# A change to a kernel

A Trainium2 kernel in raw Bass. Each change is traced through the code before it is run; then its result is given, and at the end why.

## The inputs

From the reference program:

~~~python
kernel_name = 'mk_decoder_postln_d2_seqx_r8_d26d7b'
~~~

The reference program's inputs, by name, type and shape:

~~~text
x: float32 [8, 256, 256]
ctx_2048: float32 [8, 64, 256]
L0_attn_in_proj_w: float32 [10272, 256]
L0_attn_conv_w: float32 [6144, 1, 4]
L0_attn_conv_b: float32 [6144]
L0_attn_dt_bias: float32 [32]
L0_attn_A_log: float32 [32]
L0_attn_D: float32 [32]
L0_attn_norm_w: float32 [4096]
L0_attn_out_proj_w: float32 [256, 4096]
L0_xattn_Wq: float32 [256, 256]
L0_xattn_bq: float32 [256]
L0_xattn_Wkv: float32 [256, 512]
L0_xattn_bkv: float32 [512]
L0_xattn_Wp: float32 [256, 256]
L0_xattn_bp: float32 [256]
L0_ffn_gate_w: float32 [704, 256]
L0_ffn_up_w: float32 [704, 256]
L0_ffn_down_w: float32 [256, 704]
L0_ffn_gate_s: float32 [704]
L0_ffn_up_s: float32 [704]
L0_ffn_down_s: float32 [256]
L1_attn_w_norm: float32 [256]
L1_attn_w_qkv: float32 [384, 256]
L1_attn_w_out: float32 [256, 256]
L1_xattn_Wq: float32 [256, 256]
L1_xattn_Wk: float32 [256, 256]
L1_xattn_Wv: float32 [256, 256]
L1_ffn_gate_w: float32 [64, 256]
L1_ffn_w_gate_up: float32 [64, 352, 256]
L1_ffn_w_down: float32 [64, 256, 176]
L1_ffn_ws_gate_up: float32 [704, 256]
L1_ffn_ws_down: float32 [256, 352]
~~~

## The kernel

This version passes the check below. Parts that the changes do not touch are left out, as marked.

~~~python
from contextlib import ExitStack
import numpy as np
import concourse.bass as bass
import concourse.mybir as mybir
F32 = mybir.dt.float32
BF16 = mybir.dt.bfloat16
ALU = mybir.AluOpType
ACT = mybir.ActivationFunctionType
AX = mybir.AxisListType
P = 128
E = 256
KE = E // P
B, S = 8, 256
T = B * S
NT = T // P
TPB = S // P
LN_EPS = 1e-5
LEAD = B + 1
H, HP, N, G, CK = 32, 128, 128, 8, 4
I = H * HP
HG = H // G
# ... lines 22 to 27 stand in the diff
class Resident:
    def __init__(self, nc, ctx):
        def sb(name, shape, dt):
            return ctx.enter_context(nc.sbuf_tensor(name, shape, dt))
        self.x = sb("x_rows", [P, NT, E], F32)
        self.xT = sb("x_cols", [P, KE, T], F32)
# ... lines 34 to 44 left out
def after(eng, sem, count):
    if count > 0:
        eng.wait_ge(sem, count)
def clear(nc, sems):
    with nc.Block() as block:
        @block.gpsimd
        def _(pool):
            for one in sems:
                pool.sem_clear(one)
def forget(pool, r):
    for one in r.spent:
        pool.sem_clear(one)
    r.spent.clear()
def setup_stage(nc, a, r):
    with ExitStack() as ctx, ExitStack() as ctx2:
# ... lines 60 to 64 left out
        def _(sp):
            sp.dma_start(r.xT[:], a["xT"].rearrange("(k p) t -> p k t", p=P)).then_inc(loaded, 16)
# ... lines 67 to 86 left out
def mamba_stage(nc, a, r):
    with ExitStack() as ctx:
        def sb(name, shape, dt=F32):
            return ctx.enter_context(nc.sbuf_tensor(name, shape, dt))
        def sem(name):
# ... lines 92 to 98 stand in the diff
            mamba_heads(nc, a, r, half, cum_rows, dtc, cb)
def mamba_dt(nc, a, r, cum_rows, dtc):
    with ExitStack() as ctx, ExitStack() as ctx2:
        ctx.callback(lambda: clear(nc, sems))
        def sb(name, shape, dt=F32):
            return ctx.enter_context(nc.sbuf_tensor(name, shape, dt))
        sems = []
        def sem(name):
            sems.append(ctx.enter_context(nc.semaphore(name)))
            return sems[-1]
        wdt = sb("wdt", [P, KE, H])
        hpar = sb("hpar", [H, 2])
        aneg = sb("aneg", [H, 1])
        raw = sb("dt_raw", [H, T])
        mag = sb("dt_mag", [H, T])
        both = sb("dt_cum", [2 * H, T])
        ones = sb("dt_ones", [H, S])
        ps = [ctx.enter_context(nc.psum_tensor(f"ps_dt{i}", [P, 512], F32)) for i in range(4)]
        pt = [ctx.enter_context(nc.psum_tensor(f"ps_dtt{i}", [P, 8, 2 * H], F32)) for i in range(2)]
        loaded = sem("dt_loaded")
        prodq = sem("dt_product")
        biased = sem("dt_biased")
        adt = sem("dt_adt")
# ... lines 122 to 127 stand in the diff
        @block.sync
        def _(sp):
            sp.dma_start(wdt[:], a["w_dt"].rearrange("(k p) h -> p k h", p=P)).then_inc(loaded, 16)
            sp.dma_start(hpar[:], a["dt_par"]).then_inc(loaded, 16)
            sp.wait_ge(summed, 1)
            sp.dma_start(cum_rows, both[H:2 * H, :]).then_inc(stored, 16)
            sp.wait_ge(stored, 16)
        @block.tensor
        def _(pe):
            pe.wait_ge(loaded, 32)
            for c in range(4):
                for k in range(KE):
                    mm = pe.matmul(ps[c][0:H, :], wdt[:, k, :], r.xT[:, k, c * 512:(c + 1) * 512],
# ... lines 141 to 146 stand in the diff
            mm.then_inc(turned, 1)
        @block.scalar
        def _(act):
            act.wait_ge(loaded, 32)
            act.activation(aneg[:], hpar[:, 1:2], ACT.Exp).then_inc(acted, 1)
            act.wait_ge(biased, 1)
# ... lines 153 to 158 stand in the diff
            dve.wait_ge(prodq, 1)
            for c in range(4):
                dve.tensor_scalar(raw[:, c * 512:(c + 1) * 512], ps[c][0:H, :], hpar[:, 0:1], None, ALU.add)
            dve.drain()
            dve.scalar_tensor_tensor(out=mag[:], in0=raw[:], scalar=-1.0, in1=raw[:],
                                     op0=ALU.mult, op1=ALU.max).then_inc(biased, 1)
            dve.wait_ge(softp, 1)
            dve.scalar_tensor_tensor(out=both[0:H, :], in0=raw[:], scalar=0.0, in1=mag[:],
                                     op0=ALU.max, op1=ALU.add)
# ... lines 168 to 173 stand in the diff
                                            0.0, ALU.mult, ALU.add)
# ... lines 175 to 182 stand in the diff
            dve.drain()
        ins = dve.scalar_tensor_tensor(out=out[:, :, back:S], in0=src[:, :, 0:S - back],
# ... lines 185 to 187 left out
class Pair:
    def __init__(self, g2, at):
        self.pg, self.q = divmod(at, B // 2)
        self.g2, self.g = g2, g2 * 2 + self.pg
        self.n, self.par = g2 * B + at, at % 2
def pair_turns(eng, slot, ahead):
    def turn(g2, at, last):
        g2, at = (g2, at) if at < B else (g2 + 1, at - B)
        return Pair(g2, at)
    def groups(g2, last):
        for at in range(B):
# ... lines 199 to 204 left out
def mamba_bc(nc, a, r, half, cb):
    with ExitStack() as ctx, ExitStack() as ctx2:
        ctx.callback(lambda: clear(nc, sems))
        def sb(name, shape, dt=F32):
            return ctx.enter_context(nc.sbuf_tensor(f"b{half}_{name}", shape, dt))
        sems = []
        def sem(name):
            sems.append(ctx.enter_context(nc.semaphore(f"b{half}_{name}")))
            return sems[-1]
# ... lines 214 to 231 left out
        def rows(s, u):
# ... lines 233 to 237 left out
        def _(sp):
            with sp.Fori(0, GH // 2) as g2:
                for pg in range(2):
                    sp.wait_ge(crossed, LEAD + (g2 * 2 + pg - 1) * (B // 2))
                    sp.dma_start(w[pg][:], a["w_bc"][half * GH + g2 * 2 + pg]).then_inc(loaded[pg], 16)
                    sp.dma_start(par[pg][:], a["bc_par"][half * GH + g2 * 2 + pg]).then_inc(loaded[pg], 16)
        @block.gpsimd
        def _(pool):
# ... lines 246 to 251 left out
            def slot(s):
                pool.wait_ge(kept, LEAD + s[0].n + 1)
                for u in range(2):
                    pool.tensor_tensor(rows(s[0], u), rows(s[0], u), mask[:], ALU.mult)
            pair_turns(pool, slot, 0)
        @block.tensor
        def _(pe):
# ... lines 259 to 276 left out
            def slot(s):
                if s[2]:
                    project(s[2])
                if s[0]:
                    cross(s[0])
            pair_turns(pe, slot, AHEAD)
        @block.scalar
        def _(act):
            for sm in (tapped, silued, kept):
                act.drain().then_inc(sm, LEAD)
            def tap(s):
                loads(act, s)
                act.wait_ge(silued, LEAD + (s.n - 1) * BC)
                for c in range(BC):
                    act.wait_ge(projected, LEAD + s.n * BC + c + 1)
                    act.activation(pre[s.par][c][:], ps[s.par][c][:], ACT.Identity,
                                   bias=par[s.pg][:, c, CK:CK + 1], scale=par[s.pg][:, c, CK - 1:CK]).then_inc(tapped, 1)
            def silu(s):
                act.wait_ge(crossed, LEAD + s.n - 1)
                for c in range(BC):
                    act.wait_ge(convolved, LEAD + s.n * BC + c + 1)
                    act.activation(bc[s.par][c][:], pre[s.par][c][:], ACT.Silu).then_inc(silued, 1)
# ... lines 299 to 303 left out
            def slot(s):
                if s[2]:
                    tap(s[2])
                if s[0]:
                    keep(s[0])
                if s[1]:
                    silu(s[1])
            pair_turns(act, slot, AHEAD)
        @block.vector
        def _(dve):
            dve.drain().then_inc(convolved, LEAD)
            def slot(s):
                s = s[0]
                loads(dve, s)
                for c in range(BC):
                    dve.wait_ge(tapped, LEAD + s.n * BC + c + 1)
                    conv_taps(dve, pre[s.par][c], ps[s.par][c], par[s.pg][:, c, :], 0, None).then_inc(convolved, 1)
# ... lines 321 to 326 left out
        self.two, self.vb = divmod(self.p, 2)
STEPS = [Step(n) for n in range(GH * NP)]
def head_slots(first, last, body):
    for k in range(first, len(STEPS) * HG + last):
        body(k)
def at_head(h):
    return (STEPS[h // HG], h % HG, h) if 0 <= h < len(STEPS) * HG else None
def mamba_heads(nc, a, r, half, cum_rows, dtc, cb):
    with ExitStack() as ctx, ExitStack() as ctx2:
        ctx.callback(lambda: clear(nc, sems))
        def sb(name, shape, dt=F32):
            return ctx.enter_context(nc.sbuf_tensor(f"h{half}_{name}", shape, dt))
        def psum(name, shape):
            return ctx.enter_context(nc.psum_tensor(f"h{half}_{name}", shape, F32))
        sems = []
        def sem(name):
            sems.append(ctx.enter_context(nc.semaphore(f"h{half}_{name}")))
            return sems[-1]
        XG = 2
        TW = 2 * TPB
        w_in = [sb(f"w{i}", [P, KE, HG, XG, HP], F32) for i in range(2)]
        w_out = [sb(f"wo{i}", [P, HG, E]) for i in range(2)]
# ... lines 349 to 356 stand in the diff
        halves = sb("halves", [P, HG])
        tz = [sb(f"tz{i}", [P, 2 * S]) for i in range(2)]
        tx = [sb(f"tx{i}", [P, 2 * S]) for i in range(2)]
        xt = [sb(f"xt{i}", [P, TW, HP]) for i in range(2)]
        mix = [sb(f"mix{i}", [P, 2, TRI]) for i in range(2)]
        y = sb("y", [P, 2 * S])
        hh = [sb(f"h{i}", [P, 2 * S]) for i in range(HG)]
        sq = [sb(f"sq{i}", [P, 2 * S]) for i in range(2)]
        sqs = [sb(f"sqs{i}", [P, 2 * S]) for i in range(2)]
        var = sb("var", [P, TW])
        rstd = sb("rstd", [P, TW])
        px = [psum(f"px{i}", [P, 2, S]) for i in range(2)]
        pz = psum("pz", [P, 2 * S])
        pxt = psum("pxt", [P, TW, HP])
        py = psum("py", [P, 2, S])
        po = [psum(f"po{i}", [P, TPB, E]) for i in range(2)]
        pss = psum("pss", [P, 512])
        loaded = [sem(f"loaded{i}") for i in range(2)]
# ... lines 375 to 381 stand in the diff
        tapped = sem("tapped")
        gated = sem("gated")
# ... lines 384 to 388 left out
        weighed = sem("weighed")
        matched = sem("matched")
# ... lines 391 to 395 left out
        outed = sem("outed")
# ... lines 397 to 400 left out
        def slot(parts, k):
            for ahead, part in parts:
                if at_head(k + ahead):
                    part(*at_head(k + ahead))
        @block.sync
        def _(sp):
            def group(s):
                pg = s.pg
                after(sp, added, (s.g - 1) * NP)
                g = s.g * 2 + half
                sp.dma_start(w_in[pg][:], a["w_xg"][g]).then_inc(loaded[pg], 16)
                sp.dma_start(w_out[pg][:], a["w_out"][g]).then_inc(loaded[pg], 16)
# ... lines 413 to 419 stand in the diff
                if s.p == 0:
                    group(s)
                cum(s)
            sp.wait_ge(added, len(STEPS))
        @block.gpsimd
        def _(pool):
            pool.memset(halves[:], 0.5)
            pool.drain()
            def group(s):
                pg = s.pg
                pool.wait_ge(loaded[pg], (s.g2 + 1) * 64)
# ... lines 431 to 463 stand in the diff
            def project(s, j, h):
                if s.p == 0 and j == 0:
                    pe.wait_ge(loaded[s.pg], (s.g2 + 1) * 64)
                after(pe, convolved, h - 1)
                for k in range(KE):
                    mm = pe.matmul(px[j % 2][:].rearrange("p u l -> p (u l)"), w_in[s.pg][:, k, j, 0, :],
                                   r.xT[:, k, s.p * 2 * S:(s.p + 1) * 2 * S], start=(k == 0), stop=(k == KE - 1))
                mm.then_inc(projected, 1)
                after(pe, opened, h)
                for k in range(KE):
                    mm = pe.matmul(pz[:], w_in[s.pg][:, k, j, 1, :], r.xT[:, k, s.p * 2 * S:(s.p + 1) * 2 * S],
                                   start=(k == 0), stop=(k == KE - 1))
                mm.then_inc(gprojected, 1)
            def scan(s, j, h):
                pe.wait_ge(weighed, h + 1)
                pe.wait_ge(matched, h + 1)
# ... lines 480 to 490 left out
            def out(s, j, h):
                pe.wait_ge(finished, h + 1)
                if j == 0:
                    after(pe, added, s.n)
                    pe.wait_ge(scaled, s.g + 1)
                for t in range(TW):
                    mm = pe.matmul(po[t // TPB][:, t % TPB, :], hh[j][:, t * P:(t + 1) * P], w_out[s.pg][:, j, :],
                                   start=(j == 0 and t % TPB == 0), stop=(j == HG - 1), skip_group_check=True)
                mm.then_inc(outed, 1)
                if j == HG - 1:
                    pe.wait_ge(totalled, (s.n + 1) * (HG - 1))
                    after(pe, vared, s.n)
                    for t in range(TW):
                        mm = pe.matmul(pss[:, t:t + 1], sqs[s.vb][:, t * P:(t + 1) * P], r.ones[:, 0:1], start=True, stop=True)
                    mm.then_inc(pooled, 1)
            parts = ((3, project), (1, scan), (2, turn), (-1, out))
            head_slots(-3, 1, lambda k: slot(parts, k))
# ... lines 508 to 515 stand in the diff
                    after(act, pooled, s.n - 1)
                    act.activation(sqs[s.vb][:], hh[j][:], ACT.Square).then_inc(squared, 1)
                else:
                    after(act, totalled, s.n * (HG - 1) + (0, 0, -1, 1)[j])
                    act.activation(sq[j % 2][:], hh[j][:], ACT.Square).then_inc(squared, 1)
            def activate(s, j, h):
# ... lines 522 to 525 left out
                act.activation(pre[j % 2][:], px[j % 2][:], ACT.Identity,
                               bias=par[s.pg][:, j, CK:CK + 1], scale=par[s.pg][:, j, CK - 1:CK]).then_inc(tapped, 1)
                act.wait_ge(gprojected, h + 1)
                after(act, opened, h - 1)
                act.activation(tz[j % 2][:], pz[:], ACT.Tanh, scale=0.5).then_inc(gated, 1)
# ... lines 531 to 539 stand in the diff
            parts = ((2, decays), (0, square), (3, activate), (2, weigh), (3, tanh))
            head_slots(-3, 0, lambda k: slot(parts, k))
# ... lines 542 to 551 stand in the diff
                dve.wait_ge(tapped, h + 1)
                conv_taps(dve, pre[j % 2], px[j % 2], par[s.pg][:, j, :], 0, None).then_inc(convolved, 1)
            def open_(s, j, h):
                dve.wait_ge(gated, h + 1)
# ... lines 556 to 561 left out
            def finish(s, j, h):
                if j == 0:
                    dve.wait_ge(scaled, s.g + 1)
# ... lines 565 to 570 left out
            def total(s, j, h):
                if j:
                    dve.wait_ge(squared, h + 1)
                    dve.tensor_tensor(sqs[s.vb][:], sqs[s.vb][:], sq[j % 2][:], ALU.add).then_inc(totalled, 1)
            def variance(s):
                dve.wait_ge(pooled, s.n + 1)
                after(dve, rooted, s.n)
                dve.tensor_scalar(var[:], pss[:, 0:TW], 1.0 / GS, 4 * MAMBA_EPS, ALU.mult, ALU.add).then_inc(vared, 1)
            def add(s):
                dve.wait_ge(rooted, s.n + 1)
                for t in range(TW):
                    row = r.x[:, s.p * TW + t, :]
# ... lines 583 to 585 left out
            def body(k):
# ... lines 587 to 601 left out
def norm_stage(nc, a, r, index, out=None):
    tag = f"norm{index}"
    U = 4
    with ExitStack() as ctx:
        def sb(name, shape, dt=F32):
            return ctx.enter_context(nc.sbuf_tensor(f"{tag}_{name}", shape, dt))
# ... lines 608 to 610 left out
        pt = [[ctx.enter_context(nc.psum_tensor(f"{tag}_pt{i}{k}", [P, U * P], F32)) for k in range(KE)] for i in range(2)]
# ... lines 612 to 614 left out
        at = index * TURNS
# ... lines 616 to 664 left out
XH, XD = 16, E // 16
M = B * 64
KM = M // P
QS = 64
# ... lines 669 to 680 left out
        def sb(name, shape, dt=F32):
            return ctx.enter_context(nc.sbuf_tensor(name, shape, dt))
# ... lines 683 to 690 left out
def xattn0_context(nc, a, r, keysT, vals, wq, wp, bq, bp):
    with ExitStack() as ctx, ExitStack() as ctx2:
        ctx.callback(lambda: clear(nc, sems))
        def sb(name, shape, dt=F32):
            return ctx.enter_context(nc.sbuf_tensor("xc_" + name, shape, dt))
# ... lines 696 to 698 left out
        def sem(name):
            sems.append(ctx.enter_context(nc.semaphore("xc_" + name)))
            return sems[-1]
# ... lines 702 to 707 left out
        parts = sb("parts", [P, KM * XH, QS], BF16)
        ks = sb("ks", [P, KM * XH])
        kr = sb("kr", [P, KM * XH])
        vb = sb("vb", [P, KE, M])
# ... lines 712 to 716 left out
        pt = [psum(f"pt{i}", [P, 8 * P], BF16) for i in range(4)]
# ... lines 718 to 761 left out
        def _(dve):
# ... lines 763 to 795 left out
            dve.tensor_scalar(vi[:], vb[:], ROUND, None, ALU.subtract).then_inc(split, 1)
# ... lines 797 to 802 left out
def xattn0_queries(nc, a, r, keysT, vals, wq, wp, bq, bp):
    with ExitStack() as ctx:
        def sb(name, shape, dt=F32):
            return ctx.enter_context(nc.sbuf_tensor("xq_" + name, shape, dt))
        def psum(name, shape, dt=F32):
            return ctx.enter_context(nc.psum_tensor("xq_" + name, shape, dt))
        def sem(name):
            r.spent.append(ctx.enter_context(nc.semaphore("xq_" + name)))
            return r.spent[-1]
# ... lines 812 to 829 left out
        pt = psum("pt", [P, TPB, E])
        ps = [psum(f"ps{i}", [P, 2, M]) for i in range(2)]
        pa = [psum(f"pa{i}", [P, 2, M], BF16) for i in range(2)]
        po = psum("po", [P, TPB, E])
# ... lines 834 to 848 left out
        scaled = sem("scaled")
        oturned = sem("oturned")
        okept = sem("okept")
        outed = sem("outed")
# ... lines 853 to 889 left out
        def _(pe):
# ... lines 891 to 927 left out
            def mix(s, d):
# ... lines 929 to 973 left out
        def _(act):
# ... lines 975 to 978 left out
            def exp(s, d):
                act.wait_ge(topped, s * ND + d + 1)
                after(act, rounded, s * ND + d - 2)
                for par in range(2):
                    at = 2 * d + par
                    ins = act.activation(ex[(s * ND + d) % 3][:, par, :], ps[d % 2][:, par, :], ACT.Exp, bias=nmax[s % 2][:, at:at + 1],
                                         scale=qs[s % 2][:, at:at + 1], accum_out=tot[s % 2][:, at:at + 1])
# ... lines 986 to 1006 left out
        def _(dve):
# ... lines 1008 to 1044 left out
            def add(s):
                dve.wait_ge(outed, s + 1)
                dve.wait_ge(based, s + 1)
                rows = r.x[:, s * TPB:(s + 1) * TPB, :]
# ... lines 1049 to 1074 left out
FT = -(-FI // P)
def ffn0_stage(nc, a, r):
    C = 512
    with ExitStack() as ctx:
        def sb(name, shape, dt=F32):
            return ctx.enter_context(nc.sbuf_tensor("fa_" + name, shape, dt))
        def psum(name, shape, dt=F32):
            return ctx.enter_context(nc.psum_tensor("f0_" + name, shape, dt))
        def sem(name):
            return ctx.enter_context(nc.semaphore("f0_" + name))
# ... lines 1085 to 1089 left out
        sg = [sb(f"sg{i}", [P, C]) for i in range(2)]
        hid = sb("hid", [P, FT, C])
        pg = [psum(f"pg{i}", [P, C]) for i in range(2)]
        pu = [psum(f"pu{i}", [P, C]) for i in range(2)]
        po = [psum(f"po{i}", [P, 512]) for i in range(2)]
        loaded = sem("loaded")
        scaled = sem("scaled")
        gated = sem("gated")
        silued = sem("silued")
        hidden = sem("hidden")
        outed = sem("outed")
# ... lines 1101 to 1153 left out
AH, AKV = 32, 8
AD = E // AH
# ... lines 1156 to 1162 left out
        def sb(name, shape, dt=F32):
            return ctx.enter_context(nc.sbuf_tensor("a1_" + name, shape, dt))
# ... lines 1165 to 1171 left out
        def sb(name, shape, dt=F32):
            return ctx.enter_context(nc.sbuf_tensor("aw_" + name, shape, dt))
        def sem(name):
            return ctx.enter_context(nc.semaphore("aw_" + name))
# ... lines 1176 to 1221 left out
def attn1_tokens(nc, a, r, wqkv, wout, wscale):
    with ExitStack() as ctx:
        def sb(name, shape, dt=F32):
            return ctx.enter_context(nc.sbuf_tensor("at_" + name, shape, dt))
        def psum(name, shape, dt=F32):
            return ctx.enter_context(nc.psum_tensor("at_" + name, shape, dt))
        def sem(name):
            return ctx.enter_context(nc.semaphore("at_" + name))
        PARTS = 6
# ... lines 1231 to 1271 left out
        po = psum("po", [P, 2, S])
# ... lines 1273 to 1302 left out
        outed = sem("outed")
        added = sem("added")
        block = ctx.enter_context(nc.Block())
        BANKS = [("q", 0, 0), ("q", 0, 1), ("q", 1, 0), ("q", 1, 1), ("k", 0, 0), ("k", 1, 0)]
        NB = len(BANKS)
        NQ = TPB * 2
        QORDER, QCOPIES = (0, 2, 4), ((1, 0), (3, 0), (5, 2))
        KORDER, KCOPIES = (0, 1, 3), ((2, 0), (4, 0), (5, 1))
# ... lines 1311 to 1349 left out
            def root(s):
                pool.wait_ge(varied, s + 1)
                pool.tensor_tensor(rs[:], ss[:], r.mhalf[:, 0:TPB], ALU.pow).then_inc(rooted, 1)
# ... lines 1353 to 1705 left out
BH, BD = 32, 8
BM = 64
RMS_EPS = 1e-6
PAD = 32
PACKS = BH // 4
def xattn1_stage(nc, a, r):
    with ExitStack() as ctx:
        def sb(name, shape, dt=F32):
            return ctx.enter_context(nc.sbuf_tensor("xs_" + name, shape, dt))
# ... lines 1715 to 1719 left out
def xattn1_context(nc, a, r, keysT, vals, wq):
    with ExitStack() as ctx:
        def sb(name, shape, dt=F32):
            return ctx.enter_context(nc.sbuf_tensor("xe_" + name, shape, dt))
        def sem(name):
            return ctx.enter_context(nc.semaphore("xe_" + name))
# ... lines 1726 to 1729 left out
        BHF = B // 2
# ... lines 1731 to 1734 left out
        pt = [ctx.enter_context(nc.psum_tensor(f"xe_pt{i}", [P, PACKS, BM], F32)) for i in range(2)]
# ... lines 1736 to 1813 left out
def xattn1_queries(nc, a, r, keysT, vals, wq):
    with ExitStack() as ctx:
        def sb(name, shape, dt=F32):
            return ctx.enter_context(nc.sbuf_tensor("xr_" + name, shape, dt))
        def psum(name, shape, dt=F32):
            return ctx.enter_context(nc.psum_tensor("xr_" + name, shape, dt))
        def sem(name):
            return ctx.enter_context(nc.semaphore("xr_" + name))
# ... lines 1822 to 1837 left out
        pt = psum("pt", [P, 2, S])
        ps = [psum(f"ps{i}", [P, 2 * S]) for i in range(2)]
        po = [psum(f"po{i}", [P, 2, S]) for i in range(2)]
# ... lines 1841 to 1856 left out
        NI = PACKS
# ... lines 1858 to 1870 left out
        def _(pe):
# ... lines 1872 to 1898 left out
            def mix(s, m, n):
                pe.wait_ge(expd, LEAD + n + 1)
                half = m // (NI // 2)
# ... lines 1902 to 1918 left out
            def slot(cur, nxt, m):
                for ahead, part in ((2, score), (0, mix)):
                    if m + ahead >= 0 and item(cur, nxt, m + ahead):
                        part(*item(cur, nxt, m + ahead))
            def body(prev, cur, nxt):
# ... lines 1924 to 1943 left out
        def _(act):
            for sm in (fetched, rooted, qkept, expd):
                act.drain().then_inc(sm, LEAD)
            def operands(s):
                for i in range(4):
                    rows = slice(PAD * i, PAD * i + PAD)
                    act.activation(kT[s.par][rows, :, i * BM:(i + 1) * BM],
                                   keysT[rows, bass.ds(s.b, 1)].rearrange("p a n m -> p (a n) m"), ACT.Copy)
                for i in range(2):
                    rows = slice(BM * i, BM * i + BM)
# ... lines 1954 to 1961 left out
            def root(s):
                act.wait_ge(squared, LEAD + s.b + 1)
                act.activation(rs[:], ss[:], ACT.Sqrt).then_inc(rooted, 1)
# ... lines 1965 to 1971 left out
            def body(prev, cur, nxt):
# ... lines 1973 to 1993 left out
        def _(dve):
# ... lines 1995 to 2017 left out
            def divide(s):
# ... lines 2019 to 2029 left out
                rows = r.x[:, bass.ds(s.b * TPB, TPB), :]
                dve.tensor_tensor(rows, rows, o[:].rearrange("p u h d -> p u (h d)"), ALU.add)
                dve.drain()
            def body(prev, cur, nxt):
# ... lines 2034 to 2049 left out
FE = 176
NE, TOPK = 64, 6
FR = FE - P
# ... lines 2053 to 2060 left out
def router_stage(nc, a, r, aug, chosen):
    C = 512
    U = C // P
    with ExitStack() as ctx:
        def sb(name, shape, dt=F32):
            return ctx.enter_context(nc.sbuf_tensor("ro_" + name, shape, dt))
        def sem(name):
            r.spent.append(ctx.enter_context(nc.semaphore("ro_" + name)))
            return r.spent[-1]
# ... lines 2070 to 2080 left out
        pt = ctx.enter_context(nc.psum_tensor("ro_pt", [P, U, P], F32))
# ... lines 2082 to 2110 left out
        def _(act):
            act.wait_ge(cleared, 1)
            with act.Fori(0, T // C) as i:
# ... lines 2114 to 2116 left out
                act.activation(ex[:], ex[:], ACT.Exp).then_inc(expd, 1)
# ... lines 2118 to 2120 left out
        def _(dve):
# ... lines 2122 to 2125 left out
            with dve.Fori(0, T // C) as i:
# ... lines 2127 to 2129 left out
                dve.tensor_tensor(ex[:], pt[:, :, 0:NE], top[:, :, None].to_broadcast([P, U, NE]), ALU.subtract).then_inc(shifted, 1)
# ... lines 2131 to 2158 left out
        def sb(name, shape, dt=F32):
            return ctx.enter_context(nc.sbuf_tensor("moe_" + name, shape, dt))
# ... lines 2161 to 2173 left out
        def sb(name, shape, dt=F32):
            return ctx.enter_context(nc.sbuf_tensor("pl_" + name, shape, dt))
        def sem(name):
            r.spent.append(ctx.enter_context(nc.semaphore("pl_" + name)))
            return r.spent[-1]
        HT = NT // 2
        onesb = sb("onesb", [P, P], BF16)
        before = sb("before", [P, P], BF16)
# ... lines 2182 to 2272 left out
def experts_stage(nc, a, r, aug, slots, ends, rounds, expert, held):
    C = 512
    U = C // P
    NB = 3
    with ExitStack() as ctx:
        def sb(name, shape, dt=F32):
            return ctx.enter_context(nc.sbuf_tensor("ex_" + name, shape, dt))
        def psum(name, shape, dt=F32):
            return ctx.enter_context(nc.psum_tensor("ex_" + name, shape, dt))
        def sem(name):
            return ctx.enter_context(nc.semaphore("ex_" + name))
        w = sb("w", [P, HELD, KE, 2 * FE])
        wd = sb("wd", [FH, HELD, 2, E])
        ws = [sb(f"ws{i}", [P, KE, NB, P]) for i in range(2)]
        wsd = [sb(f"wsd{i}", [P, 2, E]) for i in range(2)]
        sg = [sb(f"sg{i}", [P, 2, C]) for i in range(2)]
        hid = [sb(f"hid{i}", [P, 2, C]) for i in range(2)]
# ... lines 2290 to 2292 left out
        xT = [sb(f"xT{i}", [P, KE, P]) for i in range(2)]
# ... lines 2294 to 2300 left out
        po = [psum(f"po{i}", [P, 512]) for i in range(2)]
        banks = [pg, ph]
        pgu, pxT, phT = pg[0:2], (pg[2], ph[2]), ph[0:2]
        sloaded = sem("sloaded")
        sgated = sem("sgated")
        ssilued = sem("ssilued")
        shidden = sem("shidden")
        souted = sem("souted")
        sadded = sem("sadded")
# ... lines 2310 to 2315 left out
        xturned = sem("xturned")
        xkept = sem("xkept")
        gated = sem("gated")
        silued = sem("silued")
        hidden = sem("hidden")
        hturned = sem("hturned")
        hkept = sem("hkept")
        outed = sem("outed")
        weighed = sem("weighed")
# ... lines 2325 to 2328 left out
        NC = T // C
# ... lines 2330 to 2342 left out
        def _(sp):
            for e in range(2):
                sp.dma_start(ws[e][:], a["moe_ws"][e]).then_inc(sloaded, 16)
                sp.dma_start(wsd[e][:], a["moe_wsd"][e]).then_inc(sloaded, 16)
            def load(e8, s):
                if not isinstance(e8, int) or s:
                    sp.wait_ge(loaded[(s + 1) % 2], (e8 * (HELD // 2) + (s + 1) // 2) * 32)
                sp.dma_start(w[:, s], a["moe_w"][bass.ds(e8 * HELD + s, 1)].rearrange("a p k f -> (a p) k f")).then_inc(loaded[s % 2], 16)
                sp.dma_start(wd[:, s], a["moe_wd"][bass.ds(e8 * HELD + s, 1)].rearrange("a p k e -> (a p) k e")).then_inc(loaded[s % 2], 16)
# ... lines 2352 to 2355 left out
            with sp.Fori(0, NE // HELD - 1) as past:
                for s in range(HELD):
                    gone = sp.value_load(ends[0:1, bass.ds(past * HELD + s, 1)], min_val=1, max_val=TILES)
                    sp.wait_ge(outed, LEAD + gone)
# ... lines 2360 to 2367 left out
        def _(pool):
# ... lines 2369 to 2373 left out
            pool.wait_ge(scattered, NT * TOPK * 16)
            pool.drain().then_inc(dispatched, 1)
            def body(past, g, i):
                pool.wait_ge(weighed, LEAD + g * RING + i + 1)
# ... lines 2378 to 2380 left out
                pool.indirect_dma_start(out=r.sums[i % 2][:, :], out_offset=bass.IndirectOffsetOnAxis(ap=sidx[i][:, 0:1], axis=0),
                                        in_=y[i % 2][:], in_offset=None, compute_op=ALU.add).then_inc(summed[i % 2], 16)
# ... lines 2383 to 2409 stand in the diff
                pe.wait_ge(xkept, LEAD + g * RING + i - 1)
                for k in range(KE):
                    mm = pe.transpose(pxT[n][:, k * P:(k + 1) * P], xg[i][:, k * P:(k + 1) * P], r.ident[:])
                mm.then_inc(xturned, 1)
            def gateup(g, i):
# ... lines 2415 to 2417 left out
                pe.wait_ge(hidden, LEAD + g * RING + i - 1)
# ... lines 2419 to 2421 left out
                mm.then_inc(gated, 1)
            def hturn(j, n):
                pe.wait_ge(hidden, LEAD + j + 1)
# ... lines 2425 to 2427 left out
                mm.then_inc(hturned, 1)
            def down(j, n):
                lane = entry(pe, held, j, HELD - 1)
                pe.wait_ge(hkept, LEAD + j + 1)
                pe.wait_ge(weighed, LEAD + j - 1)
# ... lines 2433 to 2435 left out
                mm.then_inc(outed, 1)
            def body(past, g, i):
# ... lines 2438 to 2446 left out
            more = rings(pe, body)
            hturn(more * RING + RING - 1, 1)
            down(more * RING + RING - 2, 0)
            down(more * RING + RING - 1, 1)
        @block.scalar
# ... lines 2452 to 2465 stand in the diff
                act.dma_start(xg[i][:], r.tiles[bass.ds((g * RING + i) * P, P), :]).then_inc(fetched[i], 16)
            def xkeep(g, i):
                n = i % 2
                act.wait_ge(xturned, LEAD + g * RING + i + 1)
                act.wait_ge(gated, LEAD + g * RING + i - 1)
                act.activation(xT[n][:], pxT[n][:, 0:KE * P].rearrange("p (k s) -> p k s", k=KE), ACT.Copy).then_inc(xkept, 1)
            def silu(j, n):
                act.wait_ge(gated, LEAD + j + 1)
                act.wait_ge(hidden, LEAD + j - 1)
                act.activation(gate[n][:], pgu[n][:, 0:FE], ACT.Silu).then_inc(silued, 1)
            def hkeep(j, n):
                act.wait_ge(hturned, LEAD + j + 1)
                act.wait_ge(outed, LEAD + j - 1)
                act.activation(hT[n][:], phT[n][0:FH, 0:2 * P].rearrange("p (c s) -> p c s", c=2), ACT.Copy).then_inc(hkept, 1)
            def body(past, g, i):
# ... lines 2481 to 2492 left out
            more = rings(act, body)
            for i in range(RING):
                act.wait_ge(fetched[i], (more + 2) * 16)
# ... lines 2496 to 2516 stand in the diff
                if past is not None:
                    dve.wait_ge(summed[i % 2], (past * PER + i // 2 + 1) * 16)
                dve.tensor_copy(wt[i][:], xg[i][:, bass.ds(own + E, 1)])
                dve.tensor_copy(sidx[i][:], xg[i][:, E + NE:E + NE + 1]).then_inc(noted, 1)
            def hide(j, n):
                dve.wait_ge(silued, j + 1)
                dve.wait_ge(hturned, LEAD + j - 1)
                dve.tensor_tensor(h[n][:], pgu[n][:, FE:2 * FE], gate[n][:], ALU.mult).then_inc(hidden, 1)
            def weigh(j, n, i):
                dve.wait_ge(outed, LEAD + j + 1)
                dve.tensor_scalar(y[n][:], po[n][:, 0:E], wt[i][:, 0:1], None, ALU.mult).then_inc(weighed, 1)
            def body(past, g, i):
# ... lines 2529 to 2554 left out
def layouts(i):
# ... lines 2556 to 2585 left out
    both = np.concatenate([i["L1_xattn_Wk"], i["L1_xattn_Wv"]], 0).reshape(E, 2, E)
# ... lines 2587 to 2608 left out
~~~

## The check

Each version is built for the chip and then run in the instruction-level simulator with its race detector on. The run must end, and the outputs must be finite and agree with the reference within bounds. A version can fail by a data race, a semaphore race, a deadlock, NaN or inf, wrong values, a read of memory that it has not written, or a refusal by the build. The simulator fills memory that was never written with NaN and refuses most reads of bytes that still belong to an earlier tile. The race detector takes semaphore waits and drains, with what follows from them, as order. Queue order serves between TensorE's matmuls and transposes, except in the row-tile case below; on another engine it does not order a compute instruction's write after an earlier compute instruction's read, whatever the distance. It also counts as data races, when nothing orders them, two engines on one PSUM bank and 32-partition quadrant, reads included; two matmuls from different row tiles of one tiling mode into one bank and quadrant; and two Pool instructions in which different Q7 cores both read or both write the same 16 partitions, the cores being counted from each operand's start partition. A wait on an engine's compute instruction covers its earlier compute instructions. Most reads of SBUF or PSUM bytes last written under another tensor's name are refused, padding included.

## Change 1, to the kernel above

~~~diff
--- before.py
+++ after.py
@@ -22,6 +22,7 @@
 GS = I // G
 MAMBA_EPS = 1e-6
 TRI = S + P
+FINITE = 3e38
 NPAR = CK + 2
 GH = G // 2
 NP = B // 2
@@ -92,7 +93,7 @@
             return ctx.enter_context(nc.semaphore(name))
         cum_rows = nc.dram_tensor("cum_rows", (H, T), F32, kind="Internal").ap()
         cb = sb("cb", [P, NP * GH, 2, TRI])
-        dtc = sb("dtc", [P, NT, 2 * H])
+        dtc = sb("dtc", [P, NT, H])
         mamba_dt(nc, a, r, cum_rows, dtc)
         for half in range(2):
             mamba_bc(nc, a, r, half, cb)
@@ -122,6 +123,8 @@
         softp = sem("dt_softplus")
         acted = sem("dt_acted")
         summed = sem("dt_summed")
+        scaled = sem("dt_scaled")
+        logged = sem("dt_logged")
         turned = sem("dt_turned")
         stored = sem("dt_stored")
         block = ctx2.enter_context(nc.Block())
@@ -141,6 +144,7 @@
                                    start=(k == 0), stop=(k == KE - 1))
             mm.then_inc(prodq, 1)
             pe.wait_ge(summed, 1)
+            pe.wait_ge(logged, 1)
             for t in range(NT):
                 mm = pe.transpose(pt[t // 8][:, t % 8, :], both[:, t * P:(t + 1) * P],
                                   r.ident[0:2 * H, 0:2 * H])
@@ -153,6 +157,8 @@
             act.activation(mag[:], mag[:], ACT.Exp, scale=-1.0)
             act.drain()
             act.activation(mag[:], mag[:], ACT.Ln, bias=1.0).then_inc(softp, 1)
+            act.wait_ge(scaled, 1)
+            act.activation(both[0:H, :], mag[:], ACT.Ln).then_inc(logged, 1)
         @block.vector
         def _(dve):
             dve.memset(ones[:], 1.0)
@@ -168,6 +174,7 @@
             dve.wait_ge(acted, 1)
             dve.drain()
             dve.tensor_scalar(raw[:], both[0:H, :], aneg[:, 0:1], -1.0, ALU.mult, ALU.mult)
+            dve.tensor_scalar(mag[:], both[0:H, :], 0.5, 1e-37, ALU.mult, ALU.max).then_inc(scaled, 1)
             dve.drain()
             for b in range(B):
                 sc = dve.tensor_tensor_scan(both[H:2 * H, b * S:(b + 1) * S], ones[:], raw[:, b * S:(b + 1) * S],
@@ -175,8 +182,10 @@
             sc.then_inc(summed, 1)
             dve.wait_ge(turned, 1)
             for i in range(2):
-                dve.tensor_scalar(dtc[:, 8 * i:8 * i + 8, 0:H], pt[i][:, :, 0:H], 0.5, None, ALU.mult)
-                dve.tensor_copy(dtc[:, 8 * i:8 * i + 8, H:2 * H], pt[i][:, :, H:2 * H])
+                dve.tensor_copy(dtc[:, 8 * i:8 * i + 8, :], pt[i][:, :, 0:H])
+            dve.drain()
+            for i in range(2):
+                dve.tensor_tensor(dtc[:, 8 * i:8 * i + 8, :], dtc[:, 8 * i:8 * i + 8, :], pt[i][:, :, H:2 * H], ALU.subtract)
 def conv_taps(dve, out, src, par, at, pending):
     for back in range(1, CK):
         if back > 1:
@@ -349,8 +358,8 @@
         par = [sb(f"par{i}", [P, HG, NPAR]) for i in range(2)]
         dskip = [sb(f"d{i}", [P, HG]) for i in range(2)]
         cumb = [sb(f"cumb{i}", [P, HG, 2, S]) for i in range(2)]
-        sel = [sb(f"sel{i}", [P, TW, 2, HG]) for i in range(2)]
-        decay = [sb(f"decay{i}", [P, 2, TRI]) for i in range(HG)]
+        sel = [sb(f"sel{i}", [P, TW, HG]) for i in range(2)]
+        decay = [sb(f"decay{i}", [P, 2, TRI]) for i in range(2)]
         pre = [sb(f"pre{i}", [P, 2, S]) for i in range(2)]
         xs = [sb(f"xs{i}", [P, 2 * S]) for i in range(HG)]
         gate = [sb(f"gate{i}", [P, 2 * S]) for i in range(HG)]
@@ -375,7 +384,6 @@
         cums = [sem(f"cums{i}") for i in range(2)]
         scaled = sem("wout_scaled")
         picked = sem("picked")
-        argued = sem("argued")
         decayed = sem("decayed")
         projected = sem("projected")
         gprojected = sem("gprojected")
@@ -413,7 +421,7 @@
                 sp.dma_start(par[pg][:], a["h_par"][g]).then_inc(loaded[pg], 16)
                 sp.dma_start(dskip[pg][:], a["d_skip"][g].partition_broadcast(P)).then_inc(loaded[pg], 16)
             def cum(s):
-                after(sp, argued, (s.n - 1) * HG)
+                after(sp, decayed, (s.n - 1) * HG)
                 sp.dma_start(cumb[s.vb][:].rearrange("p j u l -> p j (u l)"),
                              cum_rows[bass.ds((s.g * 2 + half) * HG, HG), bass.ds(s.p * 2 * S, 2 * S)].partition_broadcast(P)).then_inc(cums[s.vb], 16)
             for s in STEPS:
@@ -431,33 +439,25 @@
                 pool.tensor_tensor(dskip[pg][:], dskip[pg][:], halves[:], ALU.mult)
                 pool.tensor_tensor(w_out[pg][:], w_out[pg][:], par[pg][:, :, CK + 1:CK + 2].to_broadcast([P, HG, E]),
                                    ALU.mult).then_inc(scaled, 1)
-            def argue(s, j, h):
-                pool.wait_ge(cums[s.vb], (s.g * (NP // 2) + s.two + 1) * 16)
-                pool.wait_ge(picked, s.n + 1)
-                for u in range(2):
-                    if u == 1 and j == 0 and s.n >= 2:
-                        root(STEPS[s.n - 2])
-                    pool.tensor_scalar(decay[j][:, u, 0:S], cumb[s.vb][:, j, u, :], sel[s.vb][:, u * TPB, 1, j:j + 1], 0.0,
-                                       ALU.subtract, ALU.min)
-                    ins = pool.tensor_scalar(decay[j][:, u, S:TRI], cumb[s.vb][:, j, u, P:S], sel[s.vb][:, u * TPB + 1, 1, j:j + 1], 0.0,
-                                             ALU.subtract, ALU.min)
-                ins.then_inc(argued, 1)
             def match(s, j, h):
                 after(pool, scanned, h - 1)
                 pool.wait_ge(decayed, h + 1)
-                cbj = cb[:, bass.ds(s.p * GH + j, 1), :, :].rearrange("p a u l -> p (a u) l")
-                pool.tensor_tensor(mix[j % 2][:], decay[j][:], cbj, ALU.mult).then_inc(matched, 1)
+                both = decay[j % 2][:].rearrange("p u (b l) -> p u b l", l=P)[:, :, 0:3:2, :]
+                pool.tensor_scalar(both, both, FINITE, None, ALU.min)
+                pool.drain()
+                pool.tensor_tensor(mix[j % 2][:], decay[j % 2][:], cb[:, s.p * GH + j, :, :], ALU.mult).then_inc(matched, 1)
             def root(s):
                 pool.wait_ge(vared, s.n + 1)
                 after(pool, added, s.n)
                 pool.tensor_tensor(rstd[:], var[:], r.mhalf[:, 0:TW], ALU.pow).then_inc(rooted, 1)
-            parts = ((2, match), (3, argue))
             def body(k):
-                if k % (HG * NP) == 0 and k < len(STEPS) * HG:
-                    group(STEPS[k // HG])
-                slot(parts, k)
-            head_slots(-3, 0, body)
-            root(STEPS[-2])
+                if k % (HG * NP) == HG * NP // 2 and k // HG + NP // 2 < len(STEPS):
+                    group(STEPS[k // HG + NP // 2])
+                slot(((2, match),), k)
+                if k % HG == 1 and k > HG:
+                    root(STEPS[k // HG - 1])
+            group(STEPS[0])
+            head_slots(-2, 0, body)
             root(STEPS[-1])
         @block.tensor
         def _(pe):
@@ -508,8 +508,14 @@
         @block.scalar
         def _(act):
             def decays(s, j, h):
-                act.wait_ge(argued, h + 1)
-                act.activation(decay[j][:], decay[j][:], ACT.Exp).then_inc(decayed, 1)
+                act.wait_ge(cums[s.vb], (s.g * (NP // 2) + s.two + 1) * 16)
+                act.wait_ge(picked, s.n + 1)
+                after(act, matched, h - 1)
+                for u in range(2):
+                    act.activation(decay[j % 2][:, u, 0:S], cumb[s.vb][:, j, u, :], ACT.Exp, bias=sel[s.vb][:, u * TPB, j:j + 1])
+                    ins = act.activation(decay[j % 2][:, u, S:TRI], cumb[s.vb][:, j, u, P:S], ACT.Exp,
+                                         bias=sel[s.vb][:, u * TPB + 1, j:j + 1])
+                ins.then_inc(decayed, 1)
             def square(s, j, h):
                 act.wait_ge(finished, h + 1)
                 if j == 0:
@@ -531,9 +537,7 @@
             def weigh(s, j, h):
                 after(act, scanned, h - 1)
                 act.wait_ge(turned, h + 1)
-                for t in range(TW):
-                    ins = act.activation(xt[j % 2][:, t, :], pxt[:, t, :], ACT.Copy, scale=sel[s.vb][:, t, 0, j:j + 1])
-                ins.then_inc(weighed, 1)
+                act.activation(xt[j % 2][:], pxt[:], ACT.Copy).then_inc(weighed, 1)
             def tanh(s, j, h):
                 act.wait_ge(convolved, h + 1)
                 act.activation(tx[j % 2][:], pre[j % 2][:].rearrange("p u l -> p (u l)"), ACT.Tanh, scale=0.5).then_inc(tanhed, 1)
@@ -542,10 +546,7 @@
         @block.vector
         def _(dve):
             def select(s):
-                for t in range(TW):
-                    ins = dve.tensor_copy(sel[s.vb][:, t, :, :],
-                                          dtc[:, s.p * TW + t, :].rearrange("p (c h) -> p c h", c=2)[:, :, (s.g * 2 + half) * HG:(s.g * 2 + half + 1) * HG])
-                ins.then_inc(picked, 1)
+                dve.tensor_copy(sel[s.vb][:], dtc[:, s.p * TW:(s.p + 1) * TW, (s.g * 2 + half) * HG:(s.g * 2 + half + 1) * HG]).then_inc(picked, 1)
             def conv(s, j, h):
                 if s.p == 0 and j == 0:
                     dve.wait_ge(loaded[s.pg], (s.g2 + 1) * 64)
@@ -2383,27 +2384,31 @@
             rings(pool, body)
         @block.tensor
         def _(pe):
-            for one in (outed, hturned, gated, xturned, souted):
+            for one in (outed, hturned, gated, xturned):
                 pe.drain().then_inc(one, LEAD)
             pe.wait_ge(sloaded, 64)
-            for e in range(2):
-                with pe.Fori(0, NC // 2) as i:
-                    n = i * 2 + e * NC
-                    for v in range(2):
-                        pe.wait_ge(shidden, LEAD + n)
-                        for c in range(NB):
-                            for k in range(KE):
-                                mm = pe.matmul(banks[v][c][:], ws[e][:, k, c, :], r.xT[:, k, bass.ds(i * (2 * C) + v * C, C)],
-                                               start=(k == 0), stop=(k == KE - 1))
-                        mm.then_inc(sgated, 1)
-                    for v in range(2):
-                        pe.wait_ge(shidden, LEAD + n + v + 1)
-                        for t in range(U):
-                            pe.wait_ge(sadded, LEAD + ((n + v) * U + t - 1 if (t >= 2 or v) else n * U))
-                            pe.matmul(po[t % 2][:, 0:E], hid[v][:, 0, t * P:(t + 1) * P], wsd[e][:, 0, :], start=True, stop=False)
-                            pe.matmul(po[t % 2][:, 0:E], hid[v][0:FR, 1, t * P:(t + 1) * P], wsd[e][0:FR, 1, :],
-                                      start=False, stop=True).then_inc(souted, 1)
-            pe.wait_ge(sadded, LEAD + 2 * NC * U)
+            def shared_gate(n):
+                e, chunk = divmod(n, NC)
+                after(pe, shidden, n - 1)
+                for c in range(NB):
+                    for k in range(KE):
+                        mm = pe.matmul(banks[n % 2][c][:], ws[e][:, k, c, :], r.xT[:, k, chunk * C:(chunk + 1) * C],
+                                       start=(k == 0), stop=(k == KE - 1))
+                mm.then_inc(sgated, 1)
+            def shared_down(n):
+                e, v = n // NC, n % 2
+                pe.wait_ge(shidden, n + 1)
+                for t in range(U):
+                    after(pe, sadded, n * U + t - 1)
+                    pe.matmul(po[t % 2][:, 0:E], hid[v][:, 0, t * P:(t + 1) * P], wsd[e][:, 0, :], start=True, stop=False)
+                    pe.matmul(po[t % 2][:, 0:E], hid[v][0:FR, 1, t * P:(t + 1) * P], wsd[e][0:FR, 1, :],
+                              start=False, stop=True).then_inc(souted, 1)
+            for n in range(2 * NC + 1):
+                if n < 2 * NC:
+                    shared_gate(n)
+                if n:
+                    shared_down(n - 1)
+            pe.wait_ge(sadded, 2 * NC * U)
             def xturn(g, i):
                 n = i % 2
                 pe.wait_ge(fetched[i], (g + 1) * 16)
@@ -2452,14 +2457,12 @@
         def _(act):
             for one in (xkept, hkept):
                 act.drain().then_inc(one, LEAD)
-            for e in range(2):
-                with act.Fori(0, NC // 2) as i:
-                    n = i * 2 + e * NC
-                    for v in range(2):
-                        act.wait_ge(shidden, LEAD + n)
-                        act.wait_ge(sgated, n + v + 1)
-                        act.activation(sg[v][:, 0, :], banks[v][0][:], ACT.Silu)
-                        act.activation(sg[v][0:FR, 1, :], banks[v][2][0:FR, :], ACT.Silu).then_inc(ssilued, 1)
+            for n in range(2 * NC):
+                v = n % 2
+                after(act, shidden, n - 1)
+                act.wait_ge(sgated, n + 1)
+                act.activation(sg[v][:, 0, :], banks[v][0][:], ACT.Silu)
+                act.activation(sg[v][0:FR, 1, :], banks[v][2][0:FR, :], ACT.Silu).then_inc(ssilued, 1)
             def fetch(g, i):
                 own = entry(act, expert, g * RING + i, NE - 1)
                 act.wait_ge(ready, own + 1)
@@ -2496,21 +2499,24 @@
             hkeep(more * RING + RING - 1, 1)
         @block.vector
         def _(dve):
-            for one in (shidden, sadded, hidden, weighed):
+            for one in (hidden, weighed):
                 dve.drain().then_inc(one, LEAD)
-            for e in range(2):
-                with dve.Fori(0, NC // 2) as i:
-                    n = i * 2 + e * NC
-                    for v in range(2):
-                        dve.wait_ge(ssilued, n + v + 1)
-                        dve.wait_ge(souted, LEAD + n * U)
-                        dve.tensor_tensor(hid[v][:, 0, :], banks[v][1][:], sg[v][:, 0, :], ALU.mult)
-                        dve.tensor_tensor(hid[v][0:FR, 1, :], banks[v][2][64:64 + FR, :], sg[v][0:FR, 1, :], ALU.mult).then_inc(shidden, 1)
-                    for v in range(2):
-                        for t in range(U):
-                            dve.wait_ge(souted, LEAD + (n + v) * U + t + 1)
-                            row = r.x[:, bass.ds((i * 2 + v) * U + t, 1), :].rearrange("p a e -> p (a e)")
-                            dve.tensor_tensor(row, po[t % 2][:, 0:E], row, ALU.add).then_inc(sadded, 1)
+            def shared_hide(n):
+                v = n % 2
+                dve.wait_ge(ssilued, n + 1)
+                after(dve, souted, (n - 1) * U)
+                dve.tensor_tensor(hid[v][:, 0, :], banks[v][1][:], sg[v][:, 0, :], ALU.mult)
+                dve.tensor_tensor(hid[v][0:FR, 1, :], banks[v][2][64:64 + FR, :], sg[v][0:FR, 1, :], ALU.mult).then_inc(shidden, 1)
+            def shared_add(n):
+                for t in range(U):
+                    dve.wait_ge(souted, n * U + t + 1)
+                    row = r.x[:, (n % NC) * U + t, :]
+                    dve.tensor_tensor(row, po[t % 2][:, 0:E], row, ALU.add).then_inc(sadded, 1)
+            for n in range(2 * NC + 1):
+                if n < 2 * NC:
+                    shared_hide(n)
+                if n:
+                    shared_add(n - 1)
             def note(past, g, i):
                 own = entry(dve, expert, g * RING + i, NE - 1)
                 dve.wait_ge(fetched[i], (g + 1) * 16)
~~~

### Trace

1. Hunks in order.
- `FINITE = 3e38` is added; `dtc` shrinks to `[P, NT, H]`.
- `mamba_dt`: new semaphores `scaled`, `logged`. DVE writes `max(0.5*dt, 1e-37)` into `mag`, ACT writes its `Ln` into `both[0:H]`, PE waits on `logged`, and `dtc` becomes `pt[..0:H] - pt[..H:2H]`.
- `mamba_heads`: `sel` becomes `[P, TW, HG]`, `decay` goes from 4 buffers to 2, `argued` goes, `cum` waits on `decayed`.
- Pool: `argue` is removed, `match` clamps two blocks of `decay`, `group` and `root` move.
- ACT: `decays` computes `Exp(cumb + sel)` into `decay[j % 2]`; `weigh` is one unscaled copy. DVE `select` is one copy.
- Experts: the shared loops on PE, ACT and DVE are unrolled; `souted`, `shidden`, `sadded` lose the `LEAD` preload.

2. `mamba_dt` ordering. Can the new DVE write of `mag` pass earlier accesses? ACT's read and write of `mag` lie behind `dve.wait_ge(softp, 1)`; DVE's own read lies behind `dve.drain()`. ACT writes `both[0:H]` after `act.wait_ge(scaled, 1)`, and `scaled` sits on the later of the two DVE readers of `both[0:H]`, covering the earlier. The scans and the `cum_rows` DMA touch only `both[H:2H]`. PE waits on `summed` and `logged` before transposing. The subtraction follows a drain, has one PSUM input, and both inputs start at partition 0. Every access here is ordered.

3. The value fed to `Exp`. Constants: HG = 4, GH = 4, NP = 4, TW = 4, 16 steps, 64 heads, TRI = 384. `aneg = exp(hpar[:, 1])` is positive, `raw = dt * aneg * -1.0` is at most zero, so the scanned `cum` does not increase along a sequence. `dtc[s] = ln(dt_s/2) - cum_s`. The new activation yields `exp(cum_l - cum_s + ln(dt_s/2))`, with partition as source token s and column as target token l. Algebraically this is the old decay times the old `0.5*dt` scale, so the causal entries keep their values.

4. The non-causal entries. Columns 0:128 pair sources 0..127 with targets 0..127; columns 256:384 pair sources 128..255 with targets 128..255. In these two blocks l < s occurs, and there `cum_l - cum_s` is positive: the sum of `dt * A` over up to 127 tokens. The removed `argue` applied `ALU.subtract, ALU.min` against `0.0` before `Exp`, so the argument never exceeded zero. Now nothing bounds it before the activation. fp32 overflows at an argument near 88.7, which needs a mean `dt * A` of only about 0.7 for the pair l = 0, s = 127; softplus of a value near zero is 0.69, so one head of 32 with A near or above 1 reaches it. The body of `setup_inputs` is left out, so the sizes of `dt` and A are not printed.

5. Does the clamp close this? `both` views `decay` as `[p, u, 3, 128]` and `0:3:2` picks blocks 0 and 2, exactly the two blocks of step 4. `pool.tensor_scalar(both, both, FINITE, None, ALU.min)` turns inf into 3e38, and the product with `cb`, which `mamba_bc` multiplies by `mask`, is then zero where the mask is zero (the fill of `mask` is left out). So the outputs would be finite. But the clamp runs after `pool.wait_ge(decayed, h + 1)`: ACT has already written inf into `decay`, and Pool reads it as an operand. The constant 3e38 only serves a purpose if inf arrives there. The Trainium skill, "ScalarE: Activation LUTs", says out-of-range inputs are clamped in the profile stage and lists +Inf to +Inf for exp; what finite value or inf an argument of 100 gives, the Trainium skill does not say. In fp32 arithmetic it is inf on the way.

6. `decay` with two buffers. `decays(h)` overwrites `decay[h % 2]` after `after(act, matched, h - 1)`: h = 2 needs `matched` 1, the multiply of head 0; h = 63 needs 62, head 61. That multiply follows the clamp through `pool.drain()`. `match(h)` waits `decayed >= h + 1`. Ordered both ways. For `cumb`, step n = 2 waits `decayed >= 4`, all heads of step 0; n = 15 waits 56. The `cums` count for n = 5 (g = 1, p = 1) is (2 + 0 + 1) * 16 = 48, the third DMA on `cums[1]`.

7. Waits lost with `argue`: `cums` and `picked`, both now in `decays`. The readers of `sel` were Pool's `argue` and ACT's `weigh`; now only `decays` reads it. The DVE lines that call `select` and guard the rewrite of `sel[s.vb]` are left out. On ACT, `decays(h)` is issued before `weigh(h)` in the same slot, so a chain through `weighed` would cover it.

8. Pool schedule and cycles. `group(STEPS[0])` runs first; k = 8, 24, 40 give `STEPS[4]`, `[8]`, `[12]`; k = 56 gives index 16, refused by the bound. Four groups. At k = 24 the load needs `added >= 4`, so `add` of step 3, whose `root` ran at k = 17: no cycle. `root` runs at k = 5, 9, ..., 61 for steps 0..14, then `root(STEPS[-1])`: 16 in all. `root(0)` at k = 5 follows `match(7)` and needs `vared` 1, from PE's `out(3)` at k = 4, which follows `scan(5)` and needs `matched` 6, already given. `match(7)` needs `scanned` 6 and `decays(7)`, behind ACT's slot 4, which needs `gprojected` 8, `turned` 7: all from PE's slot 4 ahead of `out(3)`. The DVE body is left out; no printed wait closes a loop.

9. Operands. `decay`, `cumb`, `sel` are SBUF fp32; Pool touches no PSUM. The single copy reads `pxt`, one 2 KiB bank, under the unchanged waits. `select` slices heads `(s.g * 2 + half) * 4` up to 32, inside H. SBUF use shrinks.

10. Shared experts, NC = 4, n = 0..7. `shared_gate(2)` waits `shidden >= 1`: `hide(0)` is done, and through `ssilued` so is ACT's read of `banks[0]`. `shared_hide(2)` rewrites `hid[0]` after `souted >= 4`, all of `down(0)`. `shared_down(n)` tile t waits `sadded >= 4n + t - 1`, the add two tiles back on the same `po`. `banks[v][2]` is read by ACT, then DVE after `ssilued`. Row `r.x[(n % NC) * U + t]` is revisited at n + 4; that add waits on `souted`, whose matmul waited on a later `sadded` than the first visit. `down(0)` needs `add(0)` tiles, which follow `hide(1)`, which needs `gate(1)`, issued before `down(0)`. Final counts are 8 and 32, matching `pe.wait_ge(sadded, 2 * NC * U)`. Later uses of these semaphores in left-out lines are not visible.

11. Weighing. No printed line leaves a race or a cycle. The remaining fault is numeric: the bound before `Exp` is gone, and the first `decays` of a head with mean `dt * A` above about 0.7 writes inf into `decay` on every schedule, before the clamp. It rests on input sizes that are not printed; were they small, or the intermediate inf tolerated, the clamp and mask would give right values. The forecast is inf met on the way in `mamba_heads`.

Verdict before the run: it produces NaN or inf (chance of passing: 40 in 100).

### Result

The version produced NaN or inf.

~~~text
NonfiniteError: dt.float32@h0_cumb0_set:[[2048, 128], [1, 256]]_acted has 2082 nonfinite elements, 6.353759765625%
~~~

## Trying a fix

Steps 4 and 5 found it: `h0_cumb0` is `cumb[0]` in half 0, partition step HG * 2 * S = 2048, 256 columns of a first `Exp` in `decays`; 2082 of 128 * 256 = 32768 results overflow, 6.35%. The argument must be bounded before `Exp`.

~~~diff
--- before.py
+++ after.py
@@ -23,5 +23,5 @@
 MAMBA_EPS = 1e-6
 TRI = S + P
-FINITE = 3e38
+DT_CAP = 256.0
 NPAR = CK + 2
 GH = G // 2
@@ -175,5 +175,5 @@
             dve.drain()
             dve.tensor_scalar(raw[:], both[0:H, :], aneg[:, 0:1], -1.0, ALU.mult, ALU.mult)
-            dve.tensor_scalar(mag[:], both[0:H, :], 0.5, 1e-37, ALU.mult, ALU.max).then_inc(scaled, 1)
+            dve.tensor_scalar(mag[:], both[0:H, :], 1.0 / DT_CAP, 1e-37, ALU.mult, ALU.max).then_inc(scaled, 1)
             dve.drain()
             for b in range(B):
@@ -183,8 +183,8 @@
             dve.wait_ge(turned, 1)
             for i in range(2):
-                dve.tensor_copy(dtc[:, 8 * i:8 * i + 8, :], pt[i][:, :, 0:H])
+                dve.tensor_copy(dtc[:, 8 * i:8 * i + 8, :], pt[i][:, :, H:2 * H])
             dve.drain()
             for i in range(2):
-                dve.tensor_tensor(dtc[:, 8 * i:8 * i + 8, :], dtc[:, 8 * i:8 * i + 8, :], pt[i][:, :, H:2 * H], ALU.subtract)
+                dve.tensor_tensor(dtc[:, 8 * i:8 * i + 8, :], dtc[:, 8 * i:8 * i + 8, :], pt[i][:, :, 0:H], ALU.subtract)
 def conv_taps(dve, out, src, par, at, pending):
     for back in range(1, CK):
@@ -443,7 +443,4 @@
                 after(pool, scanned, h - 1)
                 pool.wait_ge(decayed, h + 1)
-                both = decay[j % 2][:].rearrange("p u (b l) -> p u b l", l=P)[:, :, 0:3:2, :]
-                pool.tensor_scalar(both, both, FINITE, None, ALU.min)
-                pool.drain()
                 pool.tensor_tensor(mix[j % 2][:], decay[j % 2][:], cb[:, s.p * GH + j, :, :], ALU.mult).then_inc(matched, 1)
             def root(s):
@@ -513,8 +510,10 @@
                 after(act, matched, h - 1)
                 for u in range(2):
-                    act.activation(decay[j % 2][:, u, 0:S], cumb[s.vb][:, j, u, :], ACT.Exp, bias=sel[s.vb][:, u * TPB, j:j + 1])
-                    ins = act.activation(decay[j % 2][:, u, S:TRI], cumb[s.vb][:, j, u, P:S], ACT.Exp,
-                                         bias=sel[s.vb][:, u * TPB + 1, j:j + 1])
-                ins.then_inc(decayed, 1)
+                    act.activation(decay[j % 2][:, u, 0:S], cumb[s.vb][:, j, u, :], ACT.Relu,
+                                   bias=sel[s.vb][:, u * TPB, j:j + 1], scale=-1.0)
+                    act.activation(decay[j % 2][:, u, S:TRI], cumb[s.vb][:, j, u, P:S], ACT.Relu,
+                                   bias=sel[s.vb][:, u * TPB + 1, j:j + 1], scale=-1.0)
+                act.drain()
+                act.activation(decay[j % 2][:], decay[j % 2][:], ACT.Exp, scale=-1.0).then_inc(decayed, 1)
             def square(s, j, h):
                 act.wait_ge(finished, h + 1)
@@ -538,5 +537,5 @@
                 after(act, scanned, h - 1)
                 act.wait_ge(turned, h + 1)
-                act.activation(xt[j % 2][:], pxt[:], ACT.Copy).then_inc(weighed, 1)
+                act.activation(xt[j % 2][:], pxt[:], ACT.Copy, scale=0.5 * DT_CAP).then_inc(weighed, 1)
             def tanh(s, j, h):
                 act.wait_ge(convolved, h + 1)
~~~

`Relu` of the negated argument, then `Exp` with scale -1.0, never exceeds 1. Dividing dt by 256 keeps causal arguments below zero for dt up to 256; `weigh` restores the factor with 128, so 0.5 * dt survives. The ACT drain orders both passes, and no wait count moves. Risks are the guard on `sel` in left-out lines, rounding of the folded logarithm, and a later fault in the unrolled shared experts. Chance of passing: 77 in 100.

The patched version passed the check.

The run confirms that bounding the argument ahead of `Exp` ends the overflow and that the unrolled shared experts pass beside it; neither hunk was tested alone, and the patched version was not run on a chip. The patch cures the fault. It gives up the single fused pass: ACT makes `Relu` passes, drains and runs one `Exp`. A dt above 256 could be capped. The guard on `sel` remains a left-out line.

## Why change 1 failed

The rule comes from the message: a nonfinite activation result stops the run, whatever a later instruction makes of it. Before the change `argue` protected `Exp` with `ALU.subtract, ALU.min` against `0.0`.

Likely only the checker objects: the `FINITE` clamp and the masked `cb` would give zero for those entries (not run; the fill of `mask` is left out).

The trace in hindsight. Steps 4 and 5 decided it, and both hold: the bound ahead of `Exp` went with `argue`, and the clamp acts only after ACT has produced the overflow.

The first result settles both doubts of step 11: the inputs are large enough to overflow, and an intermediate nonfinite value is not tolerated. Step 4 rested on a guess at the sizes of `dt` and A, step 5 on the unprinted `mask`, step 6 on the unprinted `s.g` and `s.p`, steps 7 and 8 on the unprinted DVE body. The patched version keeps the two-buffer `decay` of step 6, the `group` and `root` schedules of step 8 and the shared-expert lines of step 10, and it passed with them. No second fault showed.

To carry over. When a change folds a subtraction into the bias of an `Exp` and moves a clamp behind it, bound the argument over every element the activation covers, including those that a later mask zeroes; here the check stopped at the activation's own result.
